# A change to a kernel

A Trainium2 kernel in raw Bass. Each change is traced through the code before it is run; then its result is given, and at the end why.

## The inputs

From the reference program:

~~~python
kernel_name = 'mk_vit_tower_d2_tok_img256_r4_cf2a62'
~~~

The reference program's inputs, by name, type and shape:

~~~text
x: float32 [4, 64, 64, 64]
L0_tok_qkv_w: float32 [192, 64]
L0_tok_qkv_b: float32 [192]
L0_tok_proj_w: float32 [64, 64]
L0_tok_proj_b: float32 [64]
L0_attn_W_qkv: float32 [192, 64]
L0_attn_W_proj: float32 [64, 64]
L0_attn_b_proj: float32 [64]
L0_attn_temperature: float32 [1]
L0_ffn_route_id: int32 [64]
L0_ffn_Wi: float32 [128, 64]
L0_ffn_bi: float32 [128]
L0_ffn_Wr: float32 [2, 16, 128, 128]
L0_ffn_br: float32 [2, 16, 128]
L0_ffn_Ws: float32 [2, 1, 128, 128]
L0_ffn_bs: float32 [2, 1, 128]
L0_ffn_Wo: float32 [64, 128]
L0_ffn_bo: float32 [64]
L1_attn_Wqkv: float32 [64, 192]
L1_attn_bqkv: float32 [192]
L1_ffn_weight: float32 [1, 8, 64, 64]
L1_ffn_proj_w: float32 [8, 64]
L1_ffn_proj_b: float32 [8]
L1_ffn_scale: float32 [1, 1, 64]
~~~

## The kernel

This version passes the check below. Parts that the changes do not touch are left out, as marked.

~~~python
from contextlib import ExitStack
import numpy as np
import concourse.bass as bass
from concourse import mybir
F32 = mybir.dt.float32
BF16 = mybir.dt.bfloat16
I32 = mybir.dt.int32
ALU = mybir.AluOpType
ACT = mybir.ActivationFunctionType
AX = mybir.AxisListType
P = 128
B, H, W, C = 4, 64, 64, 64
NH, HD = 8, 8
TOK = B * H * W
TILES = TOK // P
WIN = 8
QP = 4
NQ = QP * QP
HALF = 3
KS = QP + 2 * HALF
NKL = KS * KS
NKT = WIN * WIN
PW = W + 2 * HALF
# ... lines 24 to 30 left out
ALPHA = 0.99
STRIPS = H // QP
GP = 4
def shape_tables():
# ... lines 35 to 45 left out
    scale = np.float32(HD ** -0.5)
# ... lines 47 to 76 left out
    dm = np.where(i[None, :] >= i[:, None], ALPHA ** (i[None, :] - i[:, None]), 0.0) / np.sqrt(C)
    t["decay"] = dm.astype(np.float32)
    t["decay_q"] = np.tile((ALPHA ** (i + 1) / np.sqrt(C))[None, :], (C, 2)).astype(np.float32)
    t["keep"] = np.repeat((np.arange(TOK // 256) % STRIPS != 0).astype(np.float32)[None, :], P, 0)
    t["decay_k"] = (ALPHA ** (P - 1 - i))[:, None].astype(np.float32)
    return t
def build(nc, a, out):
    ctx = ExitStack()
    with ctx:
        def sb(name, shape, dt=F32):
            return ctx.enter_context(nc.sbuf_tensor(name, shape, dt))
        def sem(name):
            return ctx.enter_context(nc.semaphore(name))
        bank = {n: ctx.enter_context(nc.psum_tensor("ps_" + n, [P, 512], F32)) for n in ("T", "J1", "AV", "OT")}
        double = [ctx.enter_context(nc.psum_tensor("ps_D%d" % n, [P, 1024], F32)) for n in range(2)]
        bank["J2"], bank["MX"] = double[0][:, 0:512], double[0][:, 512:1024]
        bank["S0"], bank["S1"] = double[1][:, 0:512], double[1][:, 512:1024]
        h = sb("h", [P, TILES, C])
# ... lines 95 to 101 stand in the diff
        temp = sb("temp", [C, 1])
        w_i = sb("w_i", [P, HID])
        experts = sb("experts", [P, NLAY, NEXP + 1, HID + 1])
# ... lines 105 to 116 left out
        zeros = sb("zeros", [C, HALF * PW])
        xin = sb("xin", [P, 4, C])
        xT = sb("xT", [P, 512])
# ... lines 120 to 129 stand in the diff
        rstd_warm = sb("table_warm", [P, 1])
        xn = sb("xn", [P, 4, C])
        xpad, kpad, q_sb = sb("xpad", [P, WIN * PW]), sb("kpad", [C, WIN * PW]), sb("q_sb", [C, 512])
# ... lines 133 to 137 left out
        keep = sb("keep", [P, NSTRIP])
        hidT = sb("hidT", [P, 3, 256])
        w_exp = sb("w_exp", [P, NLAY, HID + 1])
        qk3, qd3 = sb("qk3", [P, 512]), sb("qd3", [P, 256])
        kd3, v3, sd3 = sb("kd3", [P, 2, C]), sb("v3", [P, 2, C]), sb("sd3", [P, 2, P])
        state = sb("state", [P, 2, C])
# ... lines 144 to 148 left out
        kx_d = nc.dram_tensor("kx_d", (B, 2, C, PW * PW), F32, kind="Internal").ap()
        qs_d = nc.dram_tensor("qs_d", (C, TOK), F32, kind="Internal").ap()
# ... lines 151 to 154 left out
        s_prep = sem("experts_combined")
# ... lines 156 to 160 left out
        def wait(eng, semaphore, count, most=None):
            if isinstance(count, int):
                count = min(count, most) if most else count
                if count <= 0:
                    return
            eng.wait_ge(semaphore, count + 1)
        s_settled = sem("settled")
        def settle(eng):
            eng.sem_inc(s_settled, 1)
        core = ("max_scores", "max_done", "maxT", "negmax", "scores", "exp_done", "av_done", "rec_done",
                "norm_done", "sel_done", "attn_out", "v_ps", "v_sb", "q_in", "k_in", "x_patch", "k_patch", "proj", "h_done")
        T1 = named("tok", "x_in", "xT_ps", "xT_sb", "qk_ps", "rope_mul", "rope", *core)
        T2 = named("loc", *core)
        L = named("pre", "stats", "mv", "veps", "rstd", "xn", "xT_ps", "xT_sb", "k_ps", "q_ps", "k_sb", "q_sb", "stored", "padded")
        FF = named("ffn", "stats", "mv", "veps", "rstd", "xn", "xT_ps", "xT_sb", "w_in", "hid_ps", "hid_sb", "out_ps", "h_done")
        RT = named("ret", "stats", "mv", "veps", "rstd", "xn", "xT_ps", "xT_sb", "qk_ps", "qk_sb", "kv_ps", "kd", "v", "qd", "s_ps",
# ... lines 177 to 200 stand in the diff
            return i if not isinstance(i, int) or 0 <= i < NSTRIP else None
        def staggered(eng, strips):
            for j in range(3):
                strips(j, j % 2)
            with eng.Fori(3, NSTRIP - 1, 2) as j:
                strips(j, 1)
# ... lines 207 to 219 stand in the diff
                     (shared[:, :, :], a["shared"]), (w_o[:, :], a["w_o"]), (b_o[:, :], a["b_o"]),
                     (w_q3[:, :], a["w_q3"]), (w_k3[:, :], a["w_k3"]), (w_kv3[:, :], a["w_kv3"]), (w_gate[:, :], a["w_gate"]),
                     (w_bin[:, :], a["w_bin"]), (pair_f[:, :], a["pair"]), (scale_bc[:, :], a["scale"].broadcast_to((P, C))),
                     (route_i[:, :], a["route"]), (keep[:, :], a["keep"]), (experts[:, :, 0:NEXP, :], a["experts"])]
            for stage in (T1, T2, L, FF, RT, BN):
                for signal in stage.values():
                    sp.sem_inc(signal, 1)
            for dst, src in loads:
                sp.dma_start(dst, src).then_inc(s_w, 16)
            assert len(loads) == NLOADS
            with sp.Fori(0, NT) as i:
                wait(sp, T1["xT_ps"], i)
                sp.dma_start(xin[:, :, :], x_v[:, bass.ds(i * 4, 4), :]).then_inc(T1["x_in"], 16)
                wait(sp, T1["rope"], (i + 1) * 3)
                wait(sp, T1["scores"], i * TOKC["ng"])
                for n in range(NH):
                    sp.dma_start(q_blocks[n * HD:(n + 1) * HD, :, n, :],
                                 rot[C + n * HD:C + (n + 1) * HD, :].rearrange("d (p q) -> d p q", q=NQ)).then_inc(T1["q_in"], 16)
            sp.wait_ge(s_const, NCONST)
            for b in range(B):
                for j in range(2):
                    for at in (0, (PW - HALF) * PW):
                        sp.dma_start(kx_d[b, j, :, at:at + HALF * PW], zeros[:, :]).then_inc(L["padded"], 16)
            with sp.Fori(0, B) as b:
                with sp.Fori(0, WIN) as w:
                    i = b * WIN + w
                    dst = kx_d.rearrange("b j c n -> (b j) c n")
                    wait(sp, L["xT_sb"], i + 1 + 1)
                    settle(sp)
                    wait(sp, L["k_sb"], i + 1)
                    settle(sp)
                    wait(sp, L["q_sb"], (i + 1) * 2)
                    settle(sp)
                    sp.dma_start(dst[bass.ds(b * 2 + 1, 1), :, bass.ds((w * WIN + HALF) * PW, WIN * PW)].rearrange("a c n -> (a c) n"),
                                 xpad[0:C, :]).then_inc(L["stored"], 16)
                    sp.dma_start(dst[bass.ds(b * 2, 1), :, bass.ds((w * WIN + HALF) * PW, WIN * PW)].rearrange("a c n -> (a c) n"),
                                 kpad[:, :]).then_inc(L["stored"], 16)
                    sp.dma_start(qs_d[:, bass.ds(i * 512, 512)], q_sb[:, :]).then_inc(L["stored"], 16)
# ... lines 258 to 279 stand in the diff
            for k in range(3):
                for g in range(NG):
                    r = P // NG
                    sp.dma_start(w_parts[k * NG + g:k * NG + g + 1, :].rearrange("a (r n) -> a r n", r=r), w_3[g * r:(g + 1) * r, k:k + 1, :]).then_inc(s_moved, 16)
            def weights_in(i):
                wait(sp, FF["hid_sb"], i * 3)
                settle(sp)
                e = sp.value_load(route_x[0:1, bass.ds(i, 1)], min_val=0, max_val=NEXP)
                sp.dma_start(w_exp[:, :, :], experts[:, :, bass.ds(e, 1), :].rearrange("p l a n -> p l (a n)")).then_inc(FF["w_in"], 16)
            def store(i):
                wait(sp, BN["y"], i + 1)
                settle(sp)
                sp.dma_start(o_v[:, bass.ds(i * 2, 2), :], yo[:, :, :]).then_inc(BN["stored"], 16)
            def stores(j):
                if not isinstance(j, int) or j < NS:
                    weights_in(j)
                if not isinstance(j, int) or j >= 4:
# ... lines 297 to 299 left out
            with sp.Fori(4, NS) as j:
                stores(j)
            for j in range(NS, NS + 4):
                stores(j)
            wait(sp, BN["stored"], 16 * NS)
        @block.gpsimd
# ... lines 306 to 313 stand in the diff
                if n:
                    gp.wait_ge(s_const, n)
                gp.memset(dst, value).then_inc(s_const, 1)
            gp.wait_ge(s_const, NCONST)
            def patches(buf, n):
                v = buf[0:n, :]
                return bass.AP(v.tensor, v.offset, [list(v.ap[0]), [QP, 16], [PW, KS], [1, KS]])
            def inv_std(name, q, i, after):
                _, _, veps, rstd = ln_sb[name]
                wait(gp, *after)
                wait(gp, q["veps"], i + 1)
# ... lines 325 to 341 stand in the diff
                if not isinstance(j, int) or 1 <= j < NS + 1:
                    inv_std("ret", RT, j - 1, (FF["rstd"], j + 1, NS))
                if not isinstance(j, int) or j >= 2:
                    inv_std("bin", BN, j - 2, (RT["rstd"], j, NS))
            for j in range(2):
                inv_stds(j)
            with gp.Fori(2, NS) as j:
                inv_stds(j)
            for j in range(NS, NS + 2):
# ... lines 351 to 384 stand in the diff
                        o = bank["OT"][0:C, :].rearrange("c (r w) -> c r w", w=W)[:, r:r + QP, w:w + QP]
                        mm = pe.matmul(o, msk[:, g % 2, u * C:(u + 1) * C], selr[:, g % 2, u * NQ:(u + 1) * NQ], start=True, stop=True)
                    mm.then_inc(q["sel_done"], 1)
# ... lines 388 to 393 stand in the diff
                        values(g - 1)
                    if g >= 2:
                        select(g - 2)
            def project(q, i, n, w):
                wait(pe, q["attn_out"], i + 1)
                wait(pe, q["h_done"], i)
                for t in range(n):
                    mm = pe.matmul(bank["J2"][:, t * C:(t + 1) * C], aT[:, t * P:(t + 1) * P], w[:, :], start=True, stop=True)
                mm.then_inc(q["proj"], 1)
            def turn(src, width, n, q, k):
                settle(pe)
                for t in range(n):
                    mm = pe.transpose(bank["T"][0:width, t * P:(t + 1) * P], src(t), ident[:, :])
                mm.then_inc(q[k], 1)
            pe.wait_ge(s_w, 16 * NLOADS)
            pe.wait_ge(s_const, NCONST)
            pe.wait_ge(s_prep, 3)
            with pe.Fori(0, NT) as i:
                wait(pe, T1["x_in"], (i + 1) * 16)
                wait(pe, T1["negmax"], i)
                turn(lambda t: xin[:, t, :], C, 4, T1, "xT_ps")
                wait(pe, T1["xT_sb"], i + 1)
                wait(pe, T1["h_done"], i)
                pe.matmul(bank["J1"][:, :], w_qk[:, :], xT[:, :], start=True, stop=True)
                pe.matmul(bank["J2"][:, :], w_qk_swap[:, :], xT[:, :], start=True, stop=True).then_inc(T1["qk_ps"], 1)
                wait(pe, T1["attn_out"], i)
                for n in range(8):
                    mm = pe.matmul(bank["OT"][0:NKT, n * C:(n + 1) * C], xT[:, n * NKT:(n + 1) * NKT], w_v1[:, :], start=True, stop=True)
                mm.then_inc(T1["v_ps"], 1)
# ... lines 423 to 429 stand in the diff
                turn(lambda t: xn[:, t, :], C, 4, L, "xT_ps")
                wait(pe, L["xT_sb"], i + 2)
                wait(pe, L["k_sb"], i)
                wait(pe, L["q_sb"], i * 2)
                xw = xpad[:, :].rearrange("c (r w) -> c r w", w=PW)[:, :, HALF:HALF + W]
# ... lines 435 to 456 stand in the diff
                def weights(q, k, half):
                    wait(pe, BN["sign"], q * 8 + k + 1)
                    for u in range(4):
                        mm = pe.matmul(double[k % 2][:, u * 256:(u + 1) * 256],
                                       w_parts[:, (k * 4 + u) * P:(k * 4 + u + 1) * P], g3[:, half, :], start=True, stop=True)
                    mm.then_inc(BN["w_ps"], 1)
                def reduce(k):
# ... lines 464 to 466 left out
                    for u in range(4):
                        for t in range(2):
                            mm = pe.matmul(bank["AV"][:, t * C + (k * 4 + u) * 2:t * C + (k * 4 + u) * 2 + 2],
                                           prod[:, k % 2, u * 256 + t * P:u * 256 + (t + 1) * P], pair_sel[:, :], start=True, stop=True)
                    mm.then_inc(BN["y_part"], 1)
                for k in range(8):
# ... lines 473 to 479 left out
                    if k == 0 and f is not None:
                        wait(pe, FF["xn"], (f + 1) * 2)
                        wait(pe, RT["state"], (f - 1) * 2, 2 * NS)
                        turn(lambda t: xn_f[:, t, :], C, 2, FF, "xT_ps")
                    if k == 1:
                        if f is not None:
                            wait(pe, FF["xT_sb"], f + 1)
                            wait(pe, FF["h_done"], f)
                            pe.matmul(bank["J1"][:, 0:256], w_i[:, :], xnT[0][:, :], start=True, stop=True).then_inc(FF["hid_ps"], 1)
# ... lines 489 to 507 left out
                    if k == 3:
# ... lines 509 to 513 left out
                        if r is not None:
                            wait(pe, BN["xb"], r)
                            wait(pe, BN["xT_sb"], r)
                            for t in range(2):
                                mm = pe.matmul(bank["T"][:, t * P:(t + 1) * P], xnT[1][:, t * P:(t + 1) * P], w_kv3[:, :], start=True, stop=True)
                            mm.then_inc(RT["kv_ps"], 1)
                        if f is not None:
                            wait(pe, FF["hid_sb"], f * 3 + 2)
                            wait(pe, BN["gates"], f - 1)
                            pe.matmul(bank["J1"][:, 0:256], w_exp[:, 1, 0:HID], hidT[:, 1, :], start=True, stop=True).then_inc(FF["hid_ps"], 1)
                    if k == 4:
                        if r is not None:
                            wait(pe, RT["qk_sb"], r + 1)
                            for t in range(2):
                                mm = pe.matmul(bank["OT"][:, t * P:(t + 1) * P], qk3[:, 256 + t * P:256 + (t + 1) * P], qk3[:, t * P:(t + 1) * P],
                                               start=True, stop=True)
                            mm.then_inc(RT["s_ps"], 1)
                        if f is not None:
                            wait(pe, FF["hid_sb"], f * 3 + 3)
                            for t in range(2):
                                pe.matmul(bank["J1"][:, t * C:(t + 1) * C], hidT[:, 2, t * P:(t + 1) * P], w_o[:, :], start=True, stop=False)
                                mm = pe.matmul(bank["J1"][:, t * C:(t + 1) * C], ones_row[:, :], b_o[:, :], start=False, stop=True)
                            mm.then_inc(FF["out_ps"], 1)
                    if k == 6 and r is not None:
# ... lines 538 to 542 left out
                        for t in range(2):
                            if t:
                                wait(pe, RT["state"], r * 2 + 1)
                                settle(pe)
                            pe.matmul(bank["T"][0:C, 0:C], kd3[:, t, :], v3[:, t, :], start=True, stop=True).then_inc(RT["kv_sum"], 1)
                            pe.matmul(bank["OT"][:, t * C:(t + 1) * C], sd3[:, t, :], v3[:, t, :], start=True, stop=False)
                            mm = pe.matmul(bank["OT"][:, t * C:(t + 1) * C], qd3[:, t * P:(t + 1) * P], state[:, t, :], start=False, stop=True)
                        mm.then_inc(RT["out_ps"], 1)
                if q is not None:
                    reduce(7)
# ... lines 553 to 570 stand in the diff
            act.wait_ge(s_const, NCONST)
            act.activation(rstd_warm[:, :], ident[:, 0:1], ACT.Exp)
            act.sem_inc(T1["exp_done"], 2)
            act.sem_inc(T2["exp_done"], 2)
            act.sem_inc(BN["sign"], 2)
            act.sem_inc(L["xT_sb"], 1)
            with act.Fori(0, NT) as i:
                wait(act, T1["xT_ps"], i + 1)
# ... lines 579 to 585 stand in the diff
                wait(act, L["stored"], i * 48)
                act.activation(xpad[0:C, :].rearrange("c (r w) -> c r w", w=PW)[:, :, HALF:HALF + W],
                               bank["T"][0:C, :].rearrange("c (r w) -> c r w", w=W), ACT.Copy).then_inc(L["xT_sb"], 1)
# ... lines 589 to 599 stand in the diff
                    if q is not None:
                        wait(act, BN["w_ps"], q * 8 + k + 1)
                        wait(act, BN["prod"], q * 8 + k - 1)
                        act.activation(sgn[:, k % 2, :], double[k % 2][:, :], ACT.Sign).then_inc(BN["sign"], 1)
                    if k == 1:
                        if f is not None:
                            wait(act, FF["xT_ps"], f + 1)
                            act.activation(xnT[0][0:C, :], bank["T"][0:C, 0:256], ACT.Copy).then_inc(FF["xT_sb"], 1)
                    if k == 2:
                        if f is not None:
                            wait(act, FF["hid_ps"], f * 3 + 1)
                            wait(act, FF["out_ps"], f)
                            act.activation(hidT[:, 0, :], bank["J1"][:, 0:256], ACT.Relu).then_inc(FF["hid_sb"], 1)
                        if r is not None:
                            wait(act, RT["xT_ps"], r + 1)
                            act.activation(xnT[1][0:C, :], bank["T"][0:C, 0:256], ACT.Copy).then_inc(RT["xT_sb"], 1)
                    if k == 3:
                        if f is not None:
                            wait(act, FF["hid_ps"], f * 3 + 2)
                            act.activation(hidT[:, 1, :], bank["J1"][:, 0:256], ACT.Relu, bias=w_exp[:, 0, HID:HID + 1]).then_inc(FF["hid_sb"], 1)
                        if g is not None:
                            wait(act, BN["xT_ps"], g + 1)
                            wait(act, BN["prod"], (g - 1) * 8)
                            act.activation(xnT[2][0:C, :], bank["T"][0:C, 0:256], ACT.Copy).then_inc(BN["xT_sb"], 1)
                            act.activation(xb2[:, par, :], bank["T"][:, 0:256], ACT.Sign).then_inc(BN["xb"], 1)
                        if r is not None:
                            wait(act, RT["qk_ps"], r + 1)
                            act.activation(qk3[0:C, :], bank["OT"][0:C, :], ACT.Copy).then_inc(RT["qk_sb"], 1)
                    if k == 4:
                        if f is not None:
                            wait(act, FF["hid_ps"], f * 3 + 3)
                            act.activation(hidT[:, 2, :], bank["J1"][:, 0:256], ACT.Relu, bias=w_exp[:, 1, HID:HID + 1]).then_inc(FF["hid_sb"], 1)
                        if r is not None:
                            wait(act, RT["kv_ps"], r + 1)
                            wait(act, RT["kd"], r + 1)
                            act.activation(v3[:, :, :], bank["T"][:, 0:256].rearrange("p (t n) -> p t n", t=2)[:, :, C:2 * C], ACT.Copy).then_inc(RT["v"], 1)
# ... lines 636 to 659 stand in the diff
                for t in range(n):
                    dve.bn_stats(stats[:, t, :], src(t)).then_inc(q["stats"], 1)
                for t in range(n):
                    wait(dve, q["stats"], i * n + t + 1)
                    settle(dve)
# ... lines 665 to 667 left out
            def normalize(name, q, i, src, dst):
# ... lines 669 to 671 left out
                for t in range(mv.shape[1]):
                    s = src(t)
                    d = dst(t)
                    if len(d.shape) == 3:
                        s = s.rearrange("p (a c) -> p a c", a=1).broadcast_to((P, 2, C))
                    dve.tensor_scalar(d, s, mv[:, t, 0:1], rstd[:, t:t + 1], ALU.subtract, ALU.mult).then_inc(q["xn"], 1)
            def rows(t0, n):
                return h[:, bass.ds(t0, n), :]
            def row(t0):
                return lambda t: h[:, bass.ds(t0 + t, 1), :].rearrange("p a c -> p (a c)")
            dve.sem_inc(T1["av_done"], 2)
            dve.sem_inc(T2["av_done"], 2)
            dve.sem_inc(T1["sel_done"], 2)
            dve.sem_inc(T2["sel_done"], 2)
# ... lines 686 to 692 stand in the diff
            for l in range(NLAY):
                dve.tensor_tensor(experts[:, l, :, :], experts[:, l, :, :],
                                  shared[:, l, :].rearrange("p (a n) -> p a n", a=1).broadcast_to((P, NEXP + 1, HID + 1)), ALU.add).then_inc(s_prep, 1)
            dve.tensor_scalar(route_ok[:, :], route_i[:, :], 0.0, None, ALU.is_ge).then_inc(s_route, 1)
            dve.wait_ge(s_route, 2)
            dve.scalar_tensor_tensor(out=route_ok[:, :], in0=route_i[:, :], scalar=float(NEXP), in1=route_ok[:, :], op0=ALU.is_lt, op1=ALU.mult).then_inc(s_route, 1)
            dve.wait_ge(s_route, 3)
            dve.scalar_tensor_tensor(out=route_f[:, :], in0=route_i[:, :], scalar=-float(NEXP), in1=route_ok[:, :], op0=ALU.add, op1=ALU.mult).then_inc(s_parts, 1)
# ... lines 701 to 710 left out
            with dve.Fori(0, NT) as i:
                wait(dve, T1["qk_ps"], i + 1)
                wait(dve, T1["q_in"], i * 16 * NH)
                dve.tensor_tensor(t_cos[:, :], bank["J1"][:, :], cos[:, :], ALU.mult).then_inc(T1["rope_mul"], 1)
                dve.tensor_tensor(t_sin[:, :], bank["J2"][:, :], sin[:, :], ALU.mult).then_inc(T1["rope_mul"], 1)
                wait(dve, T1["rope_mul"], (i + 1) * 2)
                wait(dve, T1["scores"], i * TOKC["ng"])
                dve.tensor_tensor(rot[0:C, :], t_cos[0:C, :], t_sin[0:C, :], ALU.add).then_inc(T1["rope"], 1)
                for pc in range(2):
                    def half(b):
# ... lines 721 to 727 stand in the diff
            with dve.Fori(0, NT) as i:
                moments("pre", L, i, row(i * 4))
                normalize("pre", L, i, row(i * 4), lambda t: xn[:, t, :])
                wait(dve, L["q_ps"], i + 1)
                wait(dve, L["stored"], i * 48)
                for t in range(2):
# ... lines 734 to 743 stand in the diff
            def strips(j, par):
                f, r, g, q = (inside(j - k) for k in range(4))
                if f is not None:
                    moments("ffn", FF, f, row(f * 2))
                for k in range(8):
                    if q is not None:
                        wait(dve, BN["sign"], q * 8 + k + 3)
                        wait(dve, BN["y_part"], q * 8 + k - 1)
                        dve.tensor_tensor(prod[:, k % 2, :].rearrange("p (u n) -> p u n", u=4), sgn[:, k % 2, :].rearrange("p (u n) -> p u n", u=4),
                                          xb2[:, 1 - par:2 - par, :].broadcast_to((P, 4, 256)), ALU.mult).then_inc(BN["prod"], 1)
                    if k == 0:
                        if f is not None:
                            normalize("ffn", FF, f, row(f * 2), lambda t: xn_f[:, t, :])
                        if r is not None:
                            wait(dve, FF["h_done"], r + 1)
                            settle(dve)
                            moments("ret", RT, r, row(r * 2))
                    if k == 1:
                        if r is not None:
                            normalize("ret", RT, r, row(r * 2), lambda t: xn_r[:, t, :])
                            wait(dve, RT["state"], r * 2)
                            dve.tensor_scalar(state[0:C, 0, :], state[0:C, 0, :], keep[0:C, bass.ds(r, 1)], None, ALU.mult).then_inc(RT["reset"], 1)
# ... lines 766 to 771 left out
                    if k == 3:
                        if g is not None:
                            wait(dve, BN["g_ps"], g + 1)
                            wait(dve, BN["w_ps"], (g - 1) * 8)
                            dve.tensor_scalar(g3[0:3 * NG, par, :], bank["J1"][0:3 * NG, 0:256], 0.0, None, ALU.is_gt).then_inc(BN["gates"], 1)
# ... lines 777 to 780 left out
                            dve.tensor_scalar(kd3[:, :, :], bank["T"][:, 0:256].rearrange("p (t n) -> p t n", t=2)[:, :, 0:C],
                                              decay_k[:, :], None, ALU.mult).then_inc(RT["kd"], 1)
# ... lines 783 to 787 left out
                            dve.tensor_tensor(sd3[:, :, :], bank["OT"][:, 0:256].rearrange("p (t n) -> p t n", t=2),
                                              decay[:, :].rearrange("p (a n) -> p a n", a=1).broadcast_to((P, 2, P)), ALU.mult).then_inc(RT["sd"], 1)
# ... lines 790 to 805 left out
                    dve.tensor_tensor(ys[:, :, :], bank["AV"][:, 0:128].rearrange("p (t c) -> p t c", t=2),
                                      scale_bc[:, :].rearrange("p (a n) -> p a n", a=1).broadcast_to((P, 2, C)), ALU.mult).then_inc(BN["y_scaled"], 1)
# ... lines 808 to 812 left out
NSTRIP = TOK // 256
# ... lines 814 to 859 left out
~~~

## The check

Each version is built for the chip and then run in the instruction-level simulator with its race detector on. The run must end, and the outputs must be finite and agree with the reference within bounds. A version can fail by a data race, a semaphore race, a deadlock, NaN or inf, wrong values, a read of memory that it has not written, or a refusal by the build. The simulator fills memory that was never written with NaN and refuses most reads of bytes that still belong to an earlier tile.

## Change 1, to the kernel above

~~~diff
--- before.py
+++ after.py
@@ -95,7 +95,8 @@
         ident = sb("ident", [P, P])
         cos, sin = sb("cos", [P, 512]), sb("sin", [P, 512])
         headmask, sel = sb("headmask", [P, C]), sb("sel", [P, NQ])
-        onehot_f, onehot = sb("onehot_f", [32, 32 * NKL]), sb("onehot", [P, 32 * NKL], BF16)
+        onehot_f = h[0:32, 0:32 * NKL // C, :].rearrange("p t c -> p (t c)")
+        onehot = sb("onehot", [P, 32 * NKL], BF16)
         decay, decay_q, decay_k = sb("decay", [P, P]), sb("decay_q", [C, 256]), sb("decay_k", [P, 1])
         w_qk, w_qk_swap, w_v1, w_p1 = sb("w_qk", [P, 128]), sb("w_qk_swap", [P, 128]), sb("w_v1", [P, C]), sb("w_p1", [P, C])
         w_q2, w_k2, w_v2, w_p2 = sb("w_q2", [P, C]), sb("w_k2", [P, C]), sb("w_v2", [P, C]), sb("w_p2", [P, C])
@@ -120,10 +121,10 @@
         t_cos, t_sin, rot = sb("t_cos", [P, 512]), sb("t_sin", [P, 512]), sb("rot", [P, 512])
         qexp = sb("qexp", [P, NH * 512])
         q_blocks = qexp[:, :].rearrange("k (p h q) -> k p h q", h=NH, q=NQ)
-        kpatch, xpatch = sb("kpatch", [P, 16 * NKL]), sb("xpatch", [P, 16 * NKL])
+        kpatch, xpatch = sb("kpatch", [P, 2, 16 * NKL]), sb("xpatch", [P, 2, 16 * NKL])
         kst, xst = sb("kst", [P, KS * PW]), sb("xst", [C, KS * PW])
-        vsb = sb("vsb", [P, 16, P])
-        m_sb, mT = sb("m_sb", [P, P]), sb("mT", [P, P], BF16)
+        vsb = sb("vsb", [P, 2, 16, P])
+        m_sb, mT = sb("m_sb", [P, P]), sb("mT", [P, 2, P], BF16)
         prob = sb("prob", [P, 2, 512])
         rec, selr, msk = sb("rec", [P, 2, GP]), sb("selr", [P, 2, GP * NQ]), sb("msk", [P, 2, GP * C])
         aT = sb("aT", [P, 512])
@@ -177,24 +178,22 @@
                    "sd", "kv_sum", "state", "reset", "out_ps", "h_done")
         BN = named("bin", "stats", "mv", "veps", "rstd", "xn", "xT_ps", "xb", "xT_sb", "g_ps", "gates", "w_ps", "sign", "prod",
                    "y_part", "y_ps", "y_scaled", "y", "stored")
-        def cfg(s, nk, kdim, rows, keys, qview, vkeys, npatch):
-            return dict(s=s, nk=nk, kdim=kdim, rows=rows, keys=keys, q=qview, v=vkeys, np=npatch, ng=npatch // GP)
+        def operand(buf, n, at, narrow):
+            if narrow:
+                return buf[:, at * n:(at + 1) * n].bitcast(BF16).rearrange("p (n e) -> p n e", e=2)[:, :, 1]
+            return buf[:, at * n:(at + 1) * n]
         KL = C + NAUG
-        def operands(q, k, nk):
-            def of(buf, n, at, narrow):
-                if narrow:
-                    return buf[:, at * n:(at + 1) * n].bitcast(BF16).rearrange("p (n e) -> p n e", e=2)[:, :, 1]
-                return buf[:, at * n:(at + 1) * n]
-            return (lambda p, narrow: of(q, P, p, narrow)), (lambda p, narrow: of(k, nk, NKEY[nk](p), narrow))
-        NKEY = {NKT: lambda p: p // 4, NKL: lambda p: p}
-        tok_q, tok_k = operands(qexp, rot, NKT)
-        loc_q, loc_k = operands(qexp, kpatch, NKL)
+        q_half = [qexp[:, par * NH * 256:(par + 1) * NH * 256] for par in range(2)]
         def tok_at(p):
             return QP * (p // 2 % 2), WIN * (p // 4) + QP * (p % 2)
         def loc_at(p):
             return 0, QP * p
-        TOKC = dict(nv=1, s=T1, nk=NKT, np=32, ng=8, q=tok_q, k=tok_k, kv=P, v=lambda p: vsb[:, p // 4, :], at=tok_at)
-        LOCC = dict(nv=2, s=T2, nk=NKL, np=16, ng=4, q=loc_q, k=loc_k, kv=NKL, v=lambda p: vsb[0:NKL, p, :], at=loc_at)
+        TOKC = dict(nv=1, s=T1, nk=NKT, np=32, ng=8, credit=0, kv=P, at=tok_at,
+                    q=lambda par, p, narrow: operand(qexp, P, p, narrow),
+                    k=lambda par, p, narrow: operand(rot, NKT, p // 4, narrow), v=lambda par, p: vsb[:, par, p // 4, :])
+        LOCC = dict(nv=2, s=T2, nk=NKL, np=16, ng=4, credit=4, kv=NKL, at=loc_at,
+                    q=lambda par, p, narrow: operand(q_half[par], P, p, narrow),
+                    k=lambda par, p, narrow: operand(kpatch[:, par, :], NKL, p, narrow), v=lambda par, p: vsb[0:NKL, par, p, :])
         onehot_v = onehot[:, :].rearrange("k (p n) -> k p n", p=32)
         S = [bank["S0"], bank["S1"]]
         def inside(i):
@@ -207,13 +206,20 @@
                 strips(j + 1, 0)
             for j in range(NSTRIP - 1, NSTRIP + 3):
                 strips(j, j % 2)
+        def strips_ahead(eng, front, strip):
+            front(0, 0)
+            strip(0, 0, True)
+            with eng.Fori(1, NSTRIP - 1, 2) as i:
+                strip(i, 1, True)
+                strip(i + 1, 0, True)
+            strip(NSTRIP - 1, 1, False)
         NT = TOK // 512
         NS = TOK // 256
         block = ctx.enter_context(nc.Block())
         @block.sync
         def _(sp):
             loads = [(ident[:, :], a["ident"]), (cos[:, :], a["cos"]), (sin[:, :], a["sin"]), (headmask[:, :], a["headmask"]),
-                     (sel[:, :], a["sel"]), (onehot_f[:, :], a["onehot"]), (decay[:, :], a["decay"]), (decay_q[:, :], a["decay_q"]),
+                     (sel[:, :], a["sel"]), (onehot_f, a["onehot"]), (decay[:, :], a["decay"]), (decay_q[:, :], a["decay_q"]),
                      (decay_k[:, :], a["decay_k"]), (w_qk[:, :], a["w_qk"]), (w_qk_swap[:, :], a["w_qk_swap"]), (w_v1[:, :], a["w_v1"]),
                      (w_p1[:, :], a["w_p1"]), (w_q2[:, :], a["w_q2"]), (w_k2[:, :], a["w_k2"]), (w_v2[:, :], a["w_v2"]),
                      (w_p2[:, :], a["w_p2"]), (temp[:, :], a["temp"].broadcast_to((C, 1))), (w_i[:, :], a["w_i"]),
@@ -258,22 +264,27 @@
             wait(sp, L["stored"], 48 * NT)
             wait(sp, L["padded"], 16 * 4 * B)
             wait(sp, T1["scores"], NT * TOKC["ng"])
-            sp.dma_start(qexp[C:KL, 0:NH * 256], a["qaug"]).then_inc(T2["q_in"], 16)
+            for par in range(2):
+                sp.dma_start(q_half[par][C:KL, :], a["qaug"]).then_inc(T2["q_in"], 16)
+            def strip_in(b, s, par):
+                i = b * STRIPS + s
+                src = kx_d.rearrange("b j c n -> (b j) c n")
+                wait(sp, T2["x_patch"], i)
+                settle(sp)
+                sp.dma_start(xst[:, :], src[bass.ds(b * 2 + 1, 1), :, bass.ds(s * (QP * PW), KS * PW)].rearrange("a c n -> (a c) n")).then_inc(T2["k_in"], 16)
+                wait(sp, T2["k_patch"], i)
+                settle(sp)
+                sp.dma_start(kst[0:C, :], src[bass.ds(b * 2, 1), :, bass.ds(s * (QP * PW), KS * PW)].rearrange("a c n -> (a c) n")).then_inc(T2["k_in"], 16)
+                sp.dma_start(kst[C:KL, :], a["kaug"][bass.ds(s, 1), :, :].rearrange("a c n -> (a c) n")).then_inc(T2["k_in"], 16)
+                wait(sp, T2["scores"], i * LOCC["ng"])
+                wait(sp, T2["q_in"], i * 16 * NH + 32)
+                for n in range(NH):
+                    sp.dma_start(q_blocks[n * HD:(n + 1) * HD, 16 * par:16 * par + 16, n, :],
+                                 qs_d[n * HD:(n + 1) * HD, bass.ds(i * 256, 256)].rearrange("d (p q) -> d p q", q=NQ)).then_inc(T2["q_in"], 16)
             with sp.Fori(0, B) as b:
-                with sp.Fori(0, STRIPS) as s:
-                    i = b * STRIPS + s
-                    src = kx_d.rearrange("b j c n -> (b j) c n")
-                    wait(sp, T2["x_patch"], i)
-                    settle(sp)
-                    sp.dma_start(xst[:, :], src[bass.ds(b * 2 + 1, 1), :, bass.ds(s * (QP * PW), KS * PW)].rearrange("a c n -> (a c) n")).then_inc(T2["k_in"], 16)
-                    wait(sp, T2["k_patch"], i)
-                    settle(sp)
-                    sp.dma_start(kst[0:C, :], src[bass.ds(b * 2, 1), :, bass.ds(s * (QP * PW), KS * PW)].rearrange("a c n -> (a c) n")).then_inc(T2["k_in"], 16)
-                    sp.dma_start(kst[C:KL, :], a["kaug"][bass.ds(s, 1), :, :].rearrange("a c n -> (a c) n")).then_inc(T2["k_in"], 16)
-                    wait(sp, T2["scores"], i * LOCC["ng"])
-                    for n in range(NH):
-                        sp.dma_start(q_blocks[n * HD:(n + 1) * HD, 0:16, n, :],
-                                     qs_d[n * HD:(n + 1) * HD, bass.ds(i * 256, 256)].rearrange("d (p q) -> d p q", q=NQ)).then_inc(T2["q_in"], 16)
+                with sp.Fori(0, STRIPS // 2) as pair:
+                    strip_in(b, pair * 2, 0)
+                    strip_in(b, pair * 2 + 1, 1)
             sp.wait_ge(s_prep, 2)
             sp.wait_ge(s_route, 4)
             sp.wait_ge(s_parts, 5)
@@ -306,8 +317,8 @@
         def _(gp):
             fills = [(xT[:, :], 0.0), (aT[:, :], 0.0), (xnT[0][:, :], 0.0), (xnT[1][:, :], 0.0), (xnT[2][:, :], 0.0), (xT[C:C + 1, :], 1.0), (aT[C:C + 1, :], 1.0), (xnT[0][C:C + 1, :], 1.0), (xnT[1][C:C + 1, :], 1.0), (xnT[2][C:C + 1, :], 1.0),
                      (ones_row[:, :], 0.0), (ones_row[0:1, :], 1.0), (minus_half[:, :], -0.5), (zeros[:, :], 0.0), (xpad[:, :], 0.0),
-                     (kpad[:, :], 0.0), (vsb[:, :, :], 0.0), (vsb[:, :, C:C + 1], 1.0), (qexp[:, :], 0.0), (onehot[:, :], 0.0),
-                     (kpatch[:, :], 0.0), (xpatch[:, :], 0.0), (prob[:, :, :], 0.0), (qk3[:, :], 0.0), (qd3[:, :], 0.0), (state[:, :, :], 0.0),
+                     (kpad[:, :], 0.0), (vsb[:, :, :, :], 0.0), (vsb[:, :, :, C:C + 1], 1.0), (qexp[:, :], 0.0), (onehot[:, :], 0.0),
+                     (kpatch[:, :, :], 0.0), (xpatch[:, :, :], 0.0), (prob[:, :, :], 0.0), (qk3[:, :], 0.0), (qd3[:, :], 0.0), (state[:, :, :], 0.0),
                      (g3[:, :, :], 0.0), (w_parts[:, :], 0.0), (m_sb[:, :], 0.0), (experts[:, :, NEXP:NEXP + 1, :], 0.0)]
             assert len(fills) == NCONST
             for n, (dst, value) in enumerate(fills):
@@ -325,17 +336,20 @@
                 gp.tensor_tensor(rstd[:, :], veps[:, :], minus_half[:, 0:veps.shape[1]], ALU.pow).then_inc(q["rstd"], 1)
             with gp.Fori(0, NT) as i:
                 inv_std("pre", L, i, (L["rstd"], i))
-            with gp.Fori(0, NS) as i:
+            def strip_patches(i, par):
                 wait(gp, T2["k_in"], (i + 1) * 48)
                 wait(gp, T2["k_patch"], i)
                 wait(gp, T2["v_ps"], i * 2)
                 settle(gp)
-                gp.tensor_copy(xpatch[0:C, :].rearrange("c (p r w) -> c p r w", p=16, r=KS), patches(xst, C)).then_inc(T2["x_patch"], 1)
+                gp.tensor_copy(xpatch[0:C, par, :].rearrange("c (p r w) -> c p r w", p=16, r=KS), patches(xst, C)).then_inc(T2["x_patch"], 1)
                 wait(gp, T2["scores"], i * LOCC["ng"])
                 settle(gp)
                 wait(gp, T2["x_patch"], i + 1)
                 settle(gp)
-                gp.tensor_copy(kpatch[0:KL, :].rearrange("c (p r w) -> c p r w", p=16, r=KS), patches(kst, KL)).then_inc(T2["k_patch"], 1)
+                gp.tensor_copy(kpatch[0:KL, par, :].rearrange("c (p r w) -> c p r w", p=16, r=KS), patches(kst, KL)).then_inc(T2["k_patch"], 1)
+            with gp.Fori(0, NS, 2) as i:
+                strip_patches(i, 0)
+                strip_patches(i + 1, 1)
             def inv_stds(j):
                 if not isinstance(j, int) or j < NS:
                     inv_std("ffn", FF, j, (BN["rstd"], j - 2))
@@ -351,34 +365,41 @@
                 inv_stds(j)
         @block.tensor
         def _(pe):
-            def attention(c, i):
+            def peak(c, i, par, g):
                 q, nk, ng = c["s"], c["nk"], c["ng"]
-                for g in range(ng):
-                    wait(pe, q["max_done"], i * ng + g)
-                    for u in range(GP):
-                        mm = pe.matmul(bank["MX"][:, u * nk:(u + 1) * nk], c["q"](g * GP + u, True), c["k"](g * GP + u, True),
-                                       start=True, stop=True)
-                    mm.then_inc(q["max_scores"], 1)
-                wait(pe, q["max_done"], (i + 1) * ng)
+                wait(pe, q["max_done"], i * ng + g)
+                for u in range(GP):
+                    mm = pe.matmul(bank["MX"][:, u * nk:(u + 1) * nk], c["q"](par, g * GP + u, True), c["k"](par, g * GP + u, True),
+                                   start=True, stop=True)
+                mm.then_inc(q["max_scores"], 1)
+            def turn_maxima(c, i):
+                q = c["s"]
+                wait(pe, q["max_done"], (i + 1) * c["ng"])
+                wait(pe, q["negmax"], i)
                 pe.transpose(bank["T"][:, 0:P], m_sb[:, :], ident[:, :]).then_inc(q["maxT"], 1)
+            def attention(c, i, par, between=lambda g: None):
+                q, nk, ng = c["s"], c["nk"], c["ng"]
                 wait(pe, q["negmax"], i + 1)
                 def scores(g):
                     wait(pe, q["exp_done"], i * ng + g + 1)
                     settle(pe)
                     for u in range(GP):
                         o = S[g % 2][0:nk, u * P:(u + 1) * P]
-                        pe.matmul(o, c["k"](g * GP + u, False), c["q"](g * GP + u, False), start=True, stop=False)
-                        mm = pe.matmul(o, onehot_v[:, g * GP + u, 0:nk], mT[:, :], start=False, stop=True)
+                        pe.matmul(o, c["k"](par, g * GP + u, False), c["q"](par, g * GP + u, False), start=True, stop=False)
+                        mm = pe.matmul(o, onehot_v[:, g * GP + u, 0:nk], mT[:, par, :], start=False, stop=True)
                     mm.then_inc(q["scores"], 1)
                 def values(g):
                     wait(pe, q["exp_done"], i * ng + g + 3)
                     wait(pe, q["norm_done"], (i * ng + g) * 2)
                     for u in range(GP):
                         mm = pe.matmul(bank["AV"][:, u * P:(u + 1) * P], prob[0:c["kv"], g % 2, u * P:(u + 1) * P],
-                                       c["v"](g * GP + u), start=True, stop=True)
+                                       c["v"](par, g * GP + u), start=True, stop=True)
                     mm.then_inc(q["av_done"], 1)
                 def select(g):
                     wait(pe, q["norm_done"], (i * ng + g + 1) * 2)
+                    if g == 0:
+                        wait(pe, q["attn_out"], i)
+                        settle(pe)
                     for u in range(GP):
                         p = g * GP + u
                         r, w = c["at"](p)
@@ -388,6 +409,7 @@
                 for g in range(ng + 2):
                     if g < ng:
                         scores(g)
+                    between(g)
                     if 1 <= g <= ng:
                         if g == 1:
                             wait(pe, q["v_sb"], (i + 1) * c["nv"])
@@ -423,7 +445,10 @@
                 wait(pe, T1["v_sb"], i + 1)
                 wait(pe, T1["q_in"], (i + 1) * 16 * NH)
                 wait(pe, T1["rope"], (i + 1) * 3)
-                attention(TOKC, i)
+                for g in range(TOKC["ng"]):
+                    peak(TOKC, i, 0, g)
+                turn_maxima(TOKC, i)
+                attention(TOKC, i, 0)
                 project(T1, i, 4, w_p1)
             with pe.Fori(0, NT) as i:
                 wait(pe, L["xn"], (i + 1) * 4)
@@ -435,22 +460,38 @@
                 settle(pe)
                 pe.matmul(bank["J1"][0:C, :], w_k2[:, :], xw, start=True, stop=True).then_inc(L["k_ps"], 1)
                 pe.matmul(bank["J2"][0:C, :], w_q2[:, :], xw, start=True, stop=True).then_inc(L["q_ps"], 1)
-            with pe.Fori(0, NS) as i:
+            pe.sem_inc(T2["scores"], LOCC["credit"])
+            pe.sem_inc(T2["v_ps"], 2)
+            def local_values(i, par, hf):
                 wait(pe, T2["x_patch"], i + 1)
-                wait(pe, T2["k_patch"], i + 1)
-                wait(pe, T2["q_in"], (i + 1) * 16 * NH + 16)
-                for hf in range(2):
-                    if hf == 0:
-                        wait(pe, T2["attn_out"], i)
-                    else:
-                        wait(pe, T2["v_sb"], i * 2 + 1)
-                    for u in range(8):
-                        p = hf * 8 + u
-                        mm = pe.matmul(bank["OT"][0:NKL, u * C:(u + 1) * C], xpatch[:, p * NKL:(p + 1) * NKL], w_v2[:, :], start=True, stop=True)
-                    mm.then_inc(T2["v_ps"], 1)
-                wait(pe, T2["v_sb"], i * 2 + 2)
-                attention(LOCC, i)
-                project(T2, i, 2, w_p2)
+                wait(pe, T2["v_sb"], i * 2 + hf)
+                settle(pe)
+                for u in range(8):
+                    p = hf * 8 + u
+                    mm = pe.matmul(bank["J1"][0:NKL, u * C:(u + 1) * C], xpatch[:, par, p * NKL:(p + 1) * NKL], w_v2[:, :], start=True, stop=True)
+                mm.then_inc(T2["v_ps"], 1)
+            def front_part(i, par, g):
+                if g in (0, 2):
+                    local_values(i, par, g // 2)
+                if g == 0:
+                    wait(pe, T2["k_patch"], i + 1)
+                    wait(pe, T2["q_in"], (i + 1) * 16 * NH + 32)
+                if g < LOCC["ng"]:
+                    peak(LOCC, i, par, g)
+                if g == LOCC["ng"]:
+                    turn_maxima(LOCC, i)
+            def front(i, par):
+                for g in range(LOCC["ng"] + 1):
+                    front_part(i, par, g)
+            def strip(i, par, more):
+                def between(g):
+                    if more:
+                        front_part(i + 1, 1 - par, g)
+                    if g == 1 and not (isinstance(i, int) and i == 0):
+                        project(T2, i - 1, 2, w_p2)
+                attention(LOCC, i, par, between)
+            strips_ahead(pe, front, strip)
+            project(T2, NS - 1, 2, w_p2)
             pe.wait_ge(s_moved, 16 * 3 * NG + 2)
             def strips(j, par):
                 f, r, g, q = (inside(j - k) for k in range(4))
@@ -553,18 +594,20 @@
             staggered(pe, strips)
         @block.scalar
         def _(act):
-            def neg_max(c, i):
+            def neg_max(c, i, par):
                 q = c["s"]
                 wait(act, q["maxT"], i + 1)
-                act.activation(mT[:, :], bank["T"][:, 0:P], ACT.Copy, scale=-1.0).then_inc(q["negmax"], 1)
-            def attention(c, i):
+                wait(act, q["scores"], i * c["ng"])
+                act.activation(mT[:, par, :], bank["T"][:, 0:P], ACT.Copy, scale=-1.0).then_inc(q["negmax"], 1)
+            def attention(c, i, between=lambda g: None):
                 q, nk, ng = c["s"], c["nk"], c["ng"]
-                neg_max(c, i)
                 for g in range(ng):
-                    wait(act, q["scores"], i * ng + g + 1)
+                    wait(act, q["scores"], i * ng + g + 1 + c["credit"])
                     wait(act, q["av_done"], i * ng + g + 1)
                     act.activation(prob[0:nk, g % 2, :], S[g % 2][0:nk, :], ACT.Exp).then_inc(q["exp_done"], 1)
+                    between(g)
                 wait(act, q["sel_done"], (i + 1) * ng + 2)
+                wait(act, q["proj"], i)
                 n = c["np"] * NQ
                 act.activation(aT[0:C, 0:n], bank["OT"][0:C, 0:n], ACT.Copy).then_inc(q["attn_out"], 1)
             act.wait_ge(s_w, 16 * NLOADS)
@@ -579,7 +622,9 @@
                 act.activation(xT[0:C, :].rearrange("c (n r w) -> c n r w", n=8, r=WIN),
                                bank["T"][0:C, :].rearrange("c (r n w) -> c n r w", n=8, r=WIN), ACT.Copy).then_inc(T1["xT_sb"], 1)
                 wait(act, T1["v_ps"], i + 1)
-                act.activation(vsb[0:NKT, 0:8, 0:C], bank["OT"][0:NKT, :].rearrange("p (n c) -> p n c", c=C), ACT.Copy).then_inc(T1["v_sb"], 1)
+                act.activation(vsb[0:NKT, 0, 0:8, 0:C], bank["OT"][0:NKT, :].rearrange("p (n c) -> p n c", c=C), ACT.Copy).then_inc(T1["v_sb"], 1)
+                wait(act, T1["maxT"], i + 1)
+                act.activation(mT[:, 0, :], bank["T"][:, 0:P], ACT.Copy, scale=-1.0).then_inc(T1["negmax"], 1)
                 attention(TOKC, i)
             with act.Fori(0, NT) as i:
                 wait(act, L["xT_ps"], i + 1)
@@ -589,11 +634,22 @@
                 wait(act, L["k_ps"], i + 1)
                 act.activation(kpad[:, :].rearrange("c (r w) -> c r w", w=PW)[:, :, HALF:HALF + W],
                                bank["J1"][0:C, :].rearrange("c (r w) -> c r w", w=W), ACT.Copy).then_inc(L["k_sb"], 1)
-            with act.Fori(0, NS) as i:
+            def local_values(i, par, hf):
+                wait(act, T2["v_ps"], i * 2 + hf + 1 + 2)
+                wait(act, T2["av_done"], (i - 1) * LOCC["ng"] + 2)
+                act.activation(vsb[0:NKL, par, hf * 8:hf * 8 + 8, 0:C], bank["J1"][0:NKL, :].rearrange("p (n c) -> p n c", c=C), ACT.Copy).then_inc(T2["v_sb"], 1)
+            def front(i, par):
                 for hf in range(2):
-                    wait(act, T2["v_ps"], i * 2 + hf + 1)
-                    act.activation(vsb[0:NKL, hf * 8:hf * 8 + 8, 0:C], bank["OT"][0:NKL, :].rearrange("p (n c) -> p n c", c=C), ACT.Copy).then_inc(T2["v_sb"], 1)
-                attention(LOCC, i)
+                    local_values(i, par, hf)
+                neg_max(LOCC, i, par)
+            def strip(i, par, more):
+                def between(g):
+                    if more and g in (0, 2):
+                        local_values(i + 1, 1 - par, g // 2)
+                    if more and g == LOCC["ng"] - 1:
+                        neg_max(LOCC, i + 1, 1 - par)
+                attention(LOCC, i, between)
+            strips_ahead(act, front, strip)
             def strips(j, par):
                 f, r, g, q = (inside(j - k) for k in range(4))
                 for k in range(8):
@@ -636,24 +692,24 @@
             staggered(act, strips)
         @block.vector
         def _(dve):
-            def attention(c, i):
+            def maxima(c, i, g):
                 q, nk, ng = c["s"], c["nk"], c["ng"]
                 wait(dve, q["maxT"], i)
-                for g in range(ng):
-                    wait(dve, q["max_scores"], i * ng + g + 1)
-                    dve.tensor_reduce(m_sb[:, g * GP:(g + 1) * GP], bank["MX"][:, 0:GP * nk].rearrange("p (u n) -> p u n", u=GP),
-                                      AX.X, ALU.max).then_inc(q["max_done"], 1)
-                for g in range(ng):
-                    v = bank["AV"][:, :].rearrange("p (u n) -> p u n", u=GP)
-                    wait(dve, q["av_done"], i * ng + g + 3)
-                    wait(dve, q["sel_done"], i * ng + g + 1)
-                    dve.reciprocal(rec[:, g % 2, :], v[:, :, C]).then_inc(q["rec_done"], 1)
-                    dve.tensor_tensor(msk[:, g % 2, :].rearrange("p (u n) -> p u n", u=GP), v[:, :, 0:C],
-                                      headmask[:, :].rearrange("p (a n) -> p a n", a=1).broadcast_to((P, GP, C)), ALU.mult).then_inc(q["norm_done"], 1)
-                    wait(dve, q["rec_done"], i * ng + g + 1)
-                    dve.tensor_tensor(selr[:, g % 2, :].rearrange("p (u n) -> p u n", u=GP),
-                                      sel[:, :].rearrange("p (a n) -> p a n", a=1).broadcast_to((P, GP, NQ)),
-                                      rec[:, g % 2, :].rearrange("p (u a) -> p u a", a=1).broadcast_to((P, GP, NQ)), ALU.mult).then_inc(q["norm_done"], 1)
+                wait(dve, q["max_scores"], i * ng + g + 1)
+                dve.tensor_reduce(m_sb[:, g * GP:(g + 1) * GP], bank["MX"][:, 0:GP * nk].rearrange("p (u n) -> p u n", u=GP),
+                                  AX.X, ALU.max).then_inc(q["max_done"], 1)
+            def weigh(c, i, g):
+                q, ng = c["s"], c["ng"]
+                v = bank["AV"][:, :].rearrange("p (u n) -> p u n", u=GP)
+                wait(dve, q["av_done"], i * ng + g + 3)
+                wait(dve, q["sel_done"], i * ng + g + 1)
+                dve.reciprocal(rec[:, g % 2, :], v[:, :, C]).then_inc(q["rec_done"], 1)
+                dve.tensor_tensor(msk[:, g % 2, :].rearrange("p (u n) -> p u n", u=GP), v[:, :, 0:C],
+                                  headmask[:, :].rearrange("p (a n) -> p a n", a=1).broadcast_to((P, GP, C)), ALU.mult).then_inc(q["norm_done"], 1)
+                wait(dve, q["rec_done"], i * ng + g + 1)
+                dve.tensor_tensor(selr[:, g % 2, :].rearrange("p (u n) -> p u n", u=GP),
+                                  sel[:, :].rearrange("p (a n) -> p a n", a=1).broadcast_to((P, GP, NQ)),
+                                  rec[:, g % 2, :].rearrange("p (u a) -> p u a", a=1).broadcast_to((P, GP, NQ)), ALU.mult).then_inc(q["norm_done"], 1)
             def moments(name, q, i, src):
                 stats, mv, veps, _ = ln_sb[name]
                 n = stats.shape[1]
@@ -686,7 +742,7 @@
             dve.wait_ge(s_w, 16 * NLOADS)
             dve.wait_ge(s_const, NCONST)
             dve.tensor_copy(route_f[:, :], route_i[:, :]).then_inc(s_parts, 1)
-            dve.tensor_copy(onehot[0:32, :], onehot_f[:, :]).then_inc(s_prep, 1)
+            dve.tensor_copy(onehot[0:32, :], onehot_f).then_inc(s_prep, 1)
             dve.tensor_tensor(shared[:, :, 0:HID], shared[:, :, 0:HID],
                               ident[:, :].rearrange("p (a n) -> p a n", a=1).broadcast_to((P, NLAY, P)), ALU.add).then_inc(s_route, 1)
             dve.wait_ge(s_route, 1)
@@ -721,7 +777,10 @@
                         return b[C:2 * C, :].rearrange("k (n r p c) -> k p n r c", n=16, r=QP, p=2)[:, pc, :, :, :]
                     dve.tensor_tensor(rot[C:2 * C, :].rearrange("k (n p r c) -> k p n r c", n=16, r=QP, p=2)[:, pc, :, :, :],
                                       half(t_cos), half(t_sin), ALU.add).then_inc(T1["rope"], 1)
-                attention(TOKC, i)
+                for g in range(TOKC["ng"]):
+                    maxima(TOKC, i, g)
+                for g in range(TOKC["ng"]):
+                    weigh(TOKC, i, g)
                 wait(dve, T1["proj"], i + 1)
                 dve.tensor_copy(rows(i * 4, 4), bank["J2"][:, 0:256].rearrange("p (t c) -> p t c", t=4)).then_inc(T1["h_done"], 1)
             wait(dve, T1["h_done"], NT)
@@ -734,10 +793,22 @@
                     dve.tensor_scalar(q_sb[:, t * 256:(t + 1) * 256].rearrange("c (p r w) -> c p r w", p=16, r=QP),
                                       bank["J2"][0:C, t * 256:(t + 1) * 256].rearrange("c (r p w) -> c p r w", p=16, r=QP),
                                       temp[:, :], float(HD ** -0.5), ALU.mult, ALU.mult).then_inc(L["q_sb"], 1)
-            with dve.Fori(0, NS) as i:
-                attention(LOCC, i)
+            def front(i, par):
+                for g in range(LOCC["ng"]):
+                    maxima(LOCC, i, g)
+            def residual(i):
                 wait(dve, T2["proj"], i + 1)
                 dve.tensor_tensor(rows(i * 2, 2), bank["J2"][:, 0:128].rearrange("p (t c) -> p t c", t=2), rows(i * 2, 2), ALU.add).then_inc(T2["h_done"], 1)
+            def strip(i, par, more):
+                for g in range(LOCC["ng"] + 1):
+                    if g < LOCC["ng"] and more:
+                        maxima(LOCC, i + 1, g)
+                    if g == 1 and not (isinstance(i, int) and i == 0):
+                        residual(i - 1)
+                    if g:
+                        weigh(LOCC, i, g - 1)
+            strips_ahead(dve, front, strip)
+            residual(NS - 1)
             wait(dve, T2["h_done"], NS)
             def add_rows(i, ps, q):
                 dve.tensor_tensor(rows(i * 2, 2), bank[ps][:, 0:128].rearrange("p (t c) -> p t c", t=2), rows(i * 2, 2), ALU.add).then_inc(q["h_done"], 1)
~~~

### Trace

**Step 1. The hunks, in order.**
- `onehot_f` becomes a view of `h`, partitions 0:32, tiles 0:50.
- `kpatch`, `xpatch`, `vsb` and `mT` gain a parity dimension of 2.
- Operand lambdas take `par`; `q_half` splits `qexp`; `credit` is 0 or 4.
- `strips_ahead` is new, and the load list uses the new `onehot_f`.
- SP: `qaug` goes into both halves; `strip_in` adds a `q_in` wait.
- GpSimd: fills reshaped, `strip_patches` by parity.
- PE: `peak`, `turn_maxima`, `between`; local values move from `OT` to `J1`; credits go on `scores` and `v_ps`.
- ACT: `neg_max` moved and given a `scores` wait; a `proj` wait precedes the `aT` write.
- DVE: `maxima`, `weigh`, `residual` interleaved.

**Step 2. The view in `h`.** 32·NKL is 3200 and 3200/64 is 50 exactly, so the rearranged view is [32, 3200], contiguous in each partition. DMA fills it, and DVE reads it after `s_w`. Could T1 overwrite it first? The first `h` write follows `wait(dve, T1["proj"], i + 1)`; PE reaches that only after `pe.wait_ge(s_prep, 3)`, which includes the one-hot copy. No printed fill touches `h`. The alias is ordered.

**Step 3. Space and shapes.** Per partition, 12800 bytes leave; 12800 (patches), 8192 (`vsb`) and 256 (`mT`) arrive, a net 8448. Several allocations are left out, so the total cannot be formed. `NH * 256` is 2048, which is 16 blocks of 128, so `q_half[1]` starts at block 16 and agrees with `16 * par:16 * par + 16`. PSUM tensors are unchanged, and the GpSimd operands remain in SBUF.

**Step 4. Loop parity.** NSTRIP is 64. Strip 0 has parity 0; `Fori(1, 63, 2)` runs strips 1 (parity 1) and 2 (parity 0) through 61 and 62; strip 63 has parity 1 and `more` false. SP and GpSimd use even/odd parity too. Each front half is built one strip ahead, with `1 - par`.

**Step 5. The credits.** `wait` adds one for SP's initial increment. `scores` stands at 1 + 4 + n, n being completed groups.
- `wait(sp, T2["scores"], i * 4)` needs n ≥ 4i − 4: strips through i − 2 scored. For i = 1 the value 5 is met by the credit alone; for i = 2 strip 0 must finish. That is the last reader of the same half of `qexp`.
- The same count guards `kpatch` on GpSimd and `mT` in `neg_max`. Peaks of a strip precede its scores on PE.
- ACT's exp wait adds `c["credit"]`, so it needs n ≥ 4i + g + 1, the right group.
- `v_ps` stands at 1 + 2 + n; GpSimd's `i * 2` needs strips through i − 2, and ACT's `hf + 1 + 2` needs the current half.

PE issues both credits after its `s_w` wait, hence after SP's initial increments, and before its own later increments. No wait is met by a wrong set.

**Step 6. `vsb`.** `wait(act, T2["av_done"], (i - 1) * ng + 2)` against 1 + 2 + n needs n ≥ 4(i − 1): strips through i − 2 have read that parity. At i = 0 the integer count is −2 and the wait vanishes, but ACT has already passed T1's last `sel_done`, which follows all T1 value products. T1 writes only parity 0. The column of ones is filled for both parities and copies touch only 0:C.

**Step 7. SP counts.** Two `qaug` DMAs give 32. `wait(sp, T2["q_in"], i * 16 * NH + 32)` makes every earlier DMA land before the next group starts. PE waits for 160 at strip 0 and 288 at strip 1, so no partial increments of two groups mix. DMA waits for full counts, as the Trainium skill on DMA engines requires. Is the upper half still read by T1? SP first waits for T1's `scores`, NT·8. Stale q rows 0:64 are replaced for each strip by the eight head loads; off-head positions were zeroed and remain zero.

`k_in`: the next `xst` load waits for `x_patch`, issued only after all 48 arrived. That closes the shared semaphore.

**Step 8. Banks in T2.** `J1`: does L's last `k_sb` read precede the first `local_values`? PE waits for `x_patch` 1, which needs `k_in`, which SP issues after `L["stored"]`, after `k_sb`. Ordered. Later halves wait for `v_sb` `i * 2 + hf`, so ACT has copied the previous half.

`T`: `turn_maxima` waits for `negmax` i, so the previous maxima were copied. `MX`: `peak` waits for `max_done`. `J2` and `MX` are different banks of `double[0]`, so DVE reading one while PE writes the other is no collision. `J2`: `project` waits for `h_done`. `AV`: `norm_done` counts both the masked product and the product behind the reciprocal. `OT`: `select(0)` waits for `attn_out` i.

**Step 9. `aT` and `m_sb`.** `project` of strip i − 1 now runs in strip i at g = 1. ACT writes strip i's `aT` only after `wait(act, q["proj"], i)`, the project of strip i − 1. In T1 it is met by the preceding trip. `m_sb` is rewritten after `maxT` i. Stale T1 columns 16:32 meet zeros in the one-hot rows of blocks below 16.

**Step 10. Deadlock, a middle strip i.**
- g = 0: PE `scores(0)`, values half 0, `peak(i+1, 0)`. ACT runs exp 0, then copies half 0. DVE takes maximum 0.
- g = 1: PE `scores(1)`, `peak(i+1, 1)`, `project(i-1)`, `values(0)`. `attn_out` i needs only strip i − 1's selects and `project(i-2)`, both past. DVE: maximum 1, residual i − 1, weigh 0, the same order as PE's products.
- g = 2: PE needs `v_sb` from ACT's half 0, which preceded exp 1; `peak(i+1, 2)` needs maximum 1, taken before the residual. `values(1)` needs weigh 0; `select(0)` follows.
- g = 3: ACT runs exp 3, then `neg_max(i+1)`, waiting for `maxT`.
- g = 4: PE turns the maxima before `values(3)`; it needs DVE's maximum 3, which follows weigh 1, fed by `values(1)` at g = 2. It needs `negmax` of strip i, already done.

ACT's tail needs `sel_done` of strip i and `project(i-1)`, both reachable. No cycle.

**Step 11. Ends.** Strip 0 skips `project` and `residual`; strip 63 has no front. PE then runs `project(T2, 63)`, DVE `residual(63)`, and DVE waits for `h_done` 64 before the next stage. SP for strip 1 waits for nothing that strip 0 withholds: `x_patch` 1 and `k_patch` 1 come from GpSimd's strip 0, whose `k_patch`, `v_ps` and `scores` counts start satisfied and whose `k_in` count SP's strip 0 loads bring. The later stage's first PE work needs normalized `h`, which follows that chain.

**Step 12. Operands.** `mT[:, par, :]` stays BF16, beside BF16 `onehot`. `select` reads unchanged buffers. The T1 path passes parity 0, writing `vsb[0:NKT, 0, ...]` and `mT[:, 0, :]`, which are what its lambdas and scores read.

**Step 13. Weighing.** No fault is found in the printed lines. The riskiest new access is the rewrite of a parity half by SP and GpSimd while PE is one strip ahead; `wait(..., T2["scores"], i * LOCC["ng"])` with the credit of 4 closes it. What remains open is the SBUF total and any left-out line using a reshaped buffer. A pass is expected.

Verdict before the run: it passes the check (chance of passing: 86 in 100).

### Result

The version passed the check.

## Why change 1 passed

A near version failed with a semaphore race:

~~~text
SemaphoreRace: SP (I-439) increments semaphore 145:loc_q_in from 161 to 177 and is not ordered after PE (I-1188)'s wait for it >= 161, which can be met by SP (I-309) (incremented it to 17), SP (I-310) (incremented it to 33), SP (I-367) (incremented it to 49), SP (I-372) (incremented it to 65), SP (I-377) (incremented it to 81), SP (I-382) (incremented it to 97), SP (I-387) (incremented it to 113), SP (I-392) (incremented it to 129), SP (I-397) (incremented it to 145), SP (I-402) (incremented it to 161) and also by SP (I-310) (incremented it to 33), SP (I-367) (incremented it to 49), SP (I-372) (incremented it to 65), SP (I-377) (incremented it to 81), SP (I-382) (incremented it to 97), SP (I [cut]
~~~

From that version to this one:

~~~diff
--- before.py
+++ after.py
@@ -278,4 +278,5 @@
                 sp.dma_start(kst[C:KL, :], a["kaug"][bass.ds(s, 1), :, :].rearrange("a c n -> (a c) n")).then_inc(T2["k_in"], 16)
                 wait(sp, T2["scores"], i * LOCC["ng"])
+                wait(sp, T2["q_in"], i * 16 * NH + 32)
                 for n in range(NH):
                     sp.dma_start(q_blocks[n * HD:(n + 1) * HD, 16 * par:16 * par + 16, n, :],
~~~

The change lets SP run a strip ahead. Before it, `wait(sp, T2["scores"], i * LOCC["ng"])` held strip 1's query loads until strip 0 had been scored, and so until PE had passed its `q_in` wait. With `pe.sem_inc(T2["scores"], LOCC["credit"])` that wait needs 5 at strip 1, and 1 + 4 meets it with no group scored. It still protects the half of `qexp` being rewritten, but no longer separates the counts of two strips on one semaphore.

`wait(sp, T2["q_in"], i * 16 * NH + 32)` does that. At strip 1 it waits for 128 + 32 + 1 = 161: both `qaug` loads and all eight of strip 0's loads have landed before another increment can start.

The near version lacks only this line. In its message PE (I-1188) waits for 161, strip 0's value. SP (I-439) raises the count from 161 to 177, likely strip 1's first head load. The wait can then be met by two different sets of increments. The rule is in the message, and the Trainium skill's page on DMA engines gives the chip's side: with two DMAs in flight on one semaphore, a count can be reached before the earlier one has fully landed.

The trace in hindsight. Step 7 decided it. It quotes the `q_in` wait, gives counts of 160 and 288 (thresholds 161 and 289 with the initial one) and concludes that partial increments of two groups do not mix, which is what the near version's message shows going wrong. Step 5 shows why the wait is needed: the credit alone meets SP's `scores` wait at strip 1. The last step ranks the rewritten halves as the riskiest access, while the near version failed at the shared count that step 7 had closed.

Step 9's remark on zeros in the one-hot rows rests on left-out table lines. The pass settles for the checker the two doubts left open: the SBUF total and left-out uses of reshaped buffers.

To carry over. When a credit on one semaphore lets a DMA queue run a trip ahead, check every other semaphore those DMAs increment: the next trip's loads must be ordered after the consumer's wait or after all the earlier trip's increments that it counts, or a consumer's count can be met by a mixture.
